# A change to a kernel

A Trainium2 kernel in Tile. Each change is traced through the code before it is run; then its result is given, and at the end why.

## The inputs

The reference program's inputs, by name, type and shape:

~~~text
L0_attn_a_x: float32 [2, 2048, 512]
L0_attn_a_W_rvk: float32 [1536, 512]
L0_attn_a_W_out: float32 [512, 512]
L0_attn_a_time_decay: float32 [512]
L0_attn_a_time_first: float32 [512]
L0_attn_b_in_proj_w: float32 [2048, 512]
L0_attn_b_conv_w: float32 [1024, 1, 4]
L0_attn_b_conv_b: float32 [1024]
L0_attn_b_x_proj_w: float32 [160, 1024]
L0_attn_b_dt_proj_w: float32 [1024, 128]
L0_attn_b_dt_proj_b: float32 [1024]
L0_attn_b_A_log: float32 [1024, 16]
L0_attn_b_D_param: float32 [1024]
L0_attn_b_out_proj_w: float32 [512, 1024]
L0_ffn_lut: float32 [16]
L0_ffn_gate_idx: int32 [1376, 512]
L0_ffn_up_idx: int32 [1376, 512]
L0_ffn_down_idx: int32 [512, 1376]
~~~

## The kernel

This version passes the check below.

~~~python
from contextlib import ExitStack
import concourse.bass as bass
import concourse.tile as tile
from concourse import mybir
from concourse.masks import make_identity
from concourse._compat import with_exitstack
F32 = mybir.dt.float32
I32 = mybir.dt.int32
AF = mybir.ActivationFunctionType
ALU = mybir.AluOpType
PSUM = bass.MemoryType.PSUM
DRAM = bass.MemoryType.DRAM
P = 128
NTOK = 4096
SEQ = 2048
C = 512
KC = C // P
FF = 1376
NF = (FF + P - 1) // P
NLUT = 16
DI = 1024
ND = DI // P
NS = 16
RK = 128
KCONV = 4
EPS = 1e-5
TA = 512
TB = 256
SLOTS = 32
NQ = NS // 4
TINY = 1e27
HUGE = 1e30
def rows(i):
    return min(P, FF - i * P)
class Line:
    def __init__(self):
        self.items = []
    def at(self, t, fn, *args):
        self.items.append((t, len(self.items), fn, args))
    def emit(self):
        for _, _, fn, args in sorted(self.items, key=lambda item: item[:2]):
            fn(*args)
@with_exitstack
def block_kernel(ctx: ExitStack, tc: tile.TileContext, a: dict, out: bass.AP):
    nc = tc.nc
    V, S, G, PE = nc.vector, nc.scalar, nc.gpsimd, nc.tensor
    const = ctx.enter_context(tc.tile_pool(name="const", bufs=1))
    dram = ctx.enter_context(tc.tile_pool(name="dram", bufs=1, space=DRAM))
    ident = const.tile([P, P], F32, name="ident")
    make_identity(nc, ident)
    mhalf = const.tile([P, 4], F32, name="mhalf")
    G.memset(mhalf, -0.5)
    lut = const.tile([P, NLUT], F32, name="lut")
    nc.sync.dma_start(lut, a["lut"].partition_broadcast(P))
    wff = [dram.tile([P, 3 * C], F32, name=f"wff{i}") for i in range(NF)]
    x1d = [dram.tile([TA, C], F32, name=f"x1d{i}") for i in range(NTOK // TA)]
    def layernorm_T(xt, n, xnT, small, new_xn, trp):
        st = small.tile([P, n, 6], F32, tag="st", name="st")
        mv = small.tile([P, n, 2], F32, tag="mv", name="mv")
        rs = small.tile([P, n, 1], F32, tag="rs", name="rs")
        for j in range(n):
            V.bn_stats(st[:, j, :], xt(j))
            V.bn_aggr(mv[:, j, :], st[:, j, :])
        G.tensor_scalar(rs, mv[:, :, 1:2], EPS, None, ALU.add)
        G.tensor_tensor(rs[:, :, 0], rs[:, :, 0], mhalf[:, :n], ALU.pow)
        for j in range(n):
            xn = new_xn()
            V.tensor_scalar(xn, xt(j), mv[:, j, 0:1], rs[:, j, :], ALU.subtract, ALU.mult)
            tr = trp.tile([P, KC, P], F32, tag="mm", name="tr")
            for k in range(KC):
                PE.transpose(tr[:, k, :], xn[:, k * P : (k + 1) * P], ident)
            S.copy(xnT[:, :, j * P : (j + 1) * P], tr)
    with ExitStack() as pa:
        wpool = pa.enter_context(tc.tile_pool(name="a_w", bufs=1))
        xp = pa.enter_context(tc.tile_pool(name="a_x", bufs=2))
        xnp = pa.enter_context(tc.tile_pool(name="a_xn", bufs=2))
        small = pa.enter_context(tc.tile_pool(name="a_small", bufs=2))
        carp = pa.enter_context(tc.tile_pool(name="a_car", bufs=2))
        wk = pa.enter_context(tc.tile_pool(name="a_wk", bufs=11))
        lp = pa.enter_context(tc.tile_pool(name="a_lut", bufs=1))
        mmp = pa.enter_context(tc.tile_pool(name="a_mm", bufs=5, space=PSUM))
        lkp = pa.enter_context(tc.tile_pool(name="a_lk", bufs=3, space=PSUM))
        wcol = wpool.tile([P, KC], F32, name="wcol")
        ucol = wpool.tile([P, KC], F32, name="ucol")
        nc.sync.dma_start(wcol, a["time_decay"])
        nc.sync.dma_start(ucol, a["time_first"])
        S.activation(wcol, wcol, AF.Exp)
        V.tensor_scalar(wcol, wcol, -1.0, None, ALU.mult)
        wu = wpool.tile([P, KC], F32, name="wu")
        nwu = wpool.tile([P, KC], F32, name="nwu")
        V.tensor_tensor(wu, wcol, ucol, ALU.add)
        V.tensor_scalar(nwu, wu, -1.0, None, ALU.mult)
        wrvk = wpool.tile([P, KC, 3 * C], F32, name="wrvk")
        wout = wpool.tile([P, KC, C], F32, name="wout")
        def load_x(i):
            xt = xp.tile([P, TA // P, C], F32, tag="x", name="x")
            nc.sync.dma_start(
                xt, a["x"][i * TA : (i + 1) * TA, :].rearrange("(j p) c -> p j c", p=P)
            )
            return xt
        first = load_x(0)
        for k in range(KC):
            nc.sync.dma_start(wrvk[:, k, :], a["w_rvk"][k * P : (k + 1) * P, :])
        nc.sync.dma_start(wout, a["w_out"].rearrange("(k p) d -> p k d", p=P))
        poly = wpool.tile([P, NLUT], I32, name="poly")
        V.tensor_copy(poly, lut.bitcast(I32))
        for k in range(4):
            half = poly.rearrange("p (a t b) -> p a t b", t=2, b=1 << k)
            V.tensor_tensor(half[:, :, 1, :], half[:, :, 1, :], half[:, :, 0, :], ALU.bitwise_xor)
        def lookup(i):
            def it(name, bufs=1):
                return lp.tile([P, 3 * C], I32, tag=name, name=name, bufs=bufs)
            ix = it("ix", 2)
            nc.sync.dma_start(ix, a["idx"][i])
            m = [it(f"m{k}") for k in range(4)]
            for k in range(4):
                V.tensor_scalar(m[k], ix, 31 - k, 31, ALU.logical_shift_left,
                                ALU.arith_shift_right)
            m01 = it("m01")
            V.tensor_tensor(m01, m[0], m[1], ALU.bitwise_and)
            def low(to, hi):
                c = [poly[:, 4 * hi + i : 4 * hi + i + 1] for i in range(4)]
                V.tensor_scalar(to, m[0], c[1], c[0], ALU.bitwise_and, ALU.bitwise_xor)
                V.scalar_tensor_tensor(to, m[1], c[2], to, ALU.bitwise_and, ALU.bitwise_xor)
                V.scalar_tensor_tensor(to, m01, c[3], to, ALU.bitwise_and, ALU.bitwise_xor)
            g, t = it("g"), it("t", 2)
            low(t, 3)
            V.tensor_tensor(t, t, m[2], ALU.bitwise_and)
            low(g, 2)
            V.tensor_tensor(t, t, g, ALU.bitwise_xor)
            V.tensor_tensor(t, t, m[3], ALU.bitwise_and)
            low(g, 1)
            V.tensor_tensor(g, g, m[2], ALU.bitwise_and)
            V.tensor_tensor(t, t, g, ALU.bitwise_xor)
            low(g, 0)
            V.tensor_tensor(t, t, g, ALU.bitwise_xor)
            nc.sync.dma_start(wff[i], t.bitcast(F32))
        BF16 = mybir.dt.bfloat16
        rest = wpool.tile([P, NLUT], F32, name="rest")
        wide = wpool.tile([P, NLUT], F32, name="wide")
        V.tensor_copy(rest, lut)
        pieces = wpool.tile([P, 3, NLUT, P], BF16, name="pieces")
        for q in range(3):
            piece = wpool.tile([P, NLUT], BF16, name=f"piece{q}")
            V.tensor_copy(piece, rest)
            V.tensor_copy(wide, piece)
            V.tensor_tensor(rest, rest, wide, ALU.subtract)
            for j in range(NLUT):
                S.activation(pieces[:, q, j, :], ident, AF.Copy, scale=wide[:, j : j + 1])
        def lookup_pe(i):
            ix = lp.tile([P, 3 * C], I32, tag="ix", name="ix", bufs=2)
            nc.sync.dma_start(ix, a["idx"][i])
            ixb = lp.tile([P, 3 * C], BF16, tag="ixb", name="ixb", bufs=1)
            S.copy(ixb, ix)
            w = [lkp.tile([P, C], F32, tag="lk", name="lk") for _ in range(3)]
            for j in range(NLUT):
                one = lp.tile([P, 3 * C], BF16, tag="one", name="one", bufs=3)
                V.tensor_scalar(one, ixb, float(j), None, ALU.is_equal)
                for q in range(3):
                    for b in range(3):
                        PE.matmul(w[b], lhsT=pieces[:, q, j, :], rhs=one[:, b * C : (b + 1) * C],
                                  start=(j == 0 and q == 0), stop=(j == NLUT - 1 and q == 2))
            t = lp.tile([P, 3 * C], I32, tag="t", name="t", bufs=2)
            for b in range(3):
                S.copy(t.bitcast(F32)[:, b * C : (b + 1) * C], w[b])
            nc.sync.dma_start(wff[i], t.bitcast(F32))
        nchunk = NTOK // TA
        car = None
        for ci in range(nchunk):
            xt = first if ci == 0 else load_x(ci)
            xnT = xp.tile([P, KC, TA], F32, tag="xnT", name="xnT")
            layernorm_T(lambda j: xt[:, j, :], TA // P, xnT, small,
                        lambda: xnp.tile([P, C], F32, tag="xn", name="xn"), mmp)
            yT = xp.tile([P, KC, TA], F32, tag="yT", name="yT", bufs=1)
            for c in range(KC):
                def proj(which):
                    ps = mmp.tile([P, TA], F32, tag="mm", name="ps")
                    lo = which * C + c * P
                    for k in range(KC):
                        PE.matmul(ps, lhsT=wrvk[:, k, lo : lo + P], rhs=xnT[:, k, :],
                                  start=(k == 0), stop=(k == KC - 1))
                    return ps
                def t(name):
                    return wk.tile([P, TA], F32, tag="wk", name=name)
                k_ps, r_ps, v_ps = proj(2), proj(0), proj(1)
                w1 = wcol[:, c : c + 1]
                er = t("er")
                S.activation(er, r_ps, AF.Exp, scale=-1.0)
                st3 = wk.tile([P, 3, TA + 1], F32, tag="opq", name="opq", bufs=2)
                o, pp, qq = (st3[:, d, :] for d in range(3))
                if ci % (SEQ // TA) == 0:
                    V.memset(o[:, 0:1], -1e38)
                    V.memset(pp[:, 0:1], 0.0)
                    V.memset(qq[:, 0:1], 0.0)
                else:
                    S.copy(st3[:, :, 0], car[:, :, c])
                if c == 0:
                    nxt = carp.tile([P, 3, KC], F32, tag="car", name="car")
                old, new = slice(0, TA), slice(1, TA + 1)
                V.tensor_tensor_scan(o[:, new], w1.to_broadcast([P, TA]), k_ps, o[:, 0:1],
                                     ALU.add, ALU.max)
                e = t("e")
                V.scalar_tensor_tensor(e, o[:, old], w1, k_ps, ALU.add, ALU.subtract)
                a2, aa = (mmp.tile([P, TA], F32, tag="mm", name=n) for n in ("a2", "aa"))
                b2, bb, aaS = t("b2"), t("bb"), t("aaS")
                S.activation(b2, e, AF.Relu)
                S.activation(b2, b2, AF.Exp, scale=-1.0)
                S.activation(a2, e, AF.Relu, scale=-1.0)
                S.activation(a2, a2, AF.Exp, scale=-1.0)
                S.activation(bb, e, AF.Relu, bias=nwu[:, c : c + 1])
                S.activation(bb, bb, AF.Exp, scale=-1.0)
                S.activation(aaS, e, AF.Relu, bias=wu[:, c : c + 1], scale=-1.0)
                S.activation(aaS, aaS, AF.Exp, scale=-1.0)
                S.copy(aa, aaS)
                bv, vb = t("bv"), t("vb")
                V.tensor_tensor(bv, b2, v_ps, ALU.mult)
                V.tensor_tensor(vb, bb, v_ps, ALU.mult)
                V.tensor_tensor_scan(pp[:, new], a2, bv, pp[:, 0:1], ALU.mult, ALU.add)
                V.tensor_tensor_scan(qq[:, new], a2, b2, qq[:, 0:1], ALU.mult, ALU.add)
                S.copy(nxt[:, :, c], st3[:, :, TA])
                G.tensor_tensor(aaS, aaS, pp[:, old], ALU.mult)
                G.tensor_tensor(vb, aaS, vb, ALU.add)
                V.tensor_tensor(aa, aa, qq[:, old], ALU.mult)
                V.tensor_tensor(aa, aa, bb, ALU.add)
                V.scalar_tensor_tensor(aa, er, 1.0, aa, ALU.add, ALU.mult)
                V.reciprocal(aa, aa)
                V.tensor_tensor(yT[:, c, :], vb, aa, ALU.mult)
            car = nxt
            for j in range(TA // P):
                po = mmp.tile([P, C], F32, tag="mm", name="po")
                for k in range(KC):
                    PE.matmul(po, lhsT=yT[:, k, j * P : (j + 1) * P], rhs=wout[:, k, :],
                              start=(k == 0), stop=(k == KC - 1))
                V.tensor_tensor(xt[:, j, :], xt[:, j, :], po, ALU.add)
            nc.sync.dma_start(x1d[ci].rearrange("(j p) c -> p j c", p=P), xt)
            for i in range(NF * ci // nchunk, NF * (ci + 1) // nchunk):
                (lookup_pe if i % 2 else lookup)(i)
    with ExitStack() as pb:
        NWS, LEAD = 18, 8.0
        wpool = pb.enter_context(tc.tile_pool(name="b_w", bufs=1))
        xp = pb.enter_context(tc.tile_pool(name="b_x", bufs=8))
        wsp = pb.enter_context(tc.tile_pool(name="b_ws", bufs=NWS))
        tp = pb.enter_context(tc.tile_pool(name="b_T", bufs=4))
        hp = pb.enter_context(tc.tile_pool(name="b_h", bufs=7))
        up = pb.enter_context(tc.tile_pool(name="b_u", bufs=2))
        dp = pb.enter_context(tc.tile_pool(name="b_d", bufs=2))
        dbp = pb.enter_context(tc.tile_pool(name="b_db", bufs=6))
        accp = pb.enter_context(tc.tile_pool(name="b_acc", bufs=10))
        bcp = pb.enter_context(tc.tile_pool(name="b_bc", bufs=2))
        sgp = pb.enter_context(tc.tile_pool(name="b_sg", bufs=3))
        wk = pb.enter_context(tc.tile_pool(name="b_wk", bufs=2))
        small = pb.enter_context(tc.tile_pool(name="b_small", bufs=2))
        bcd_p = pb.enter_context(tc.tile_pool(name="b_bcd", bufs=2, space=DRAM))
        mmp = pb.enter_context(tc.tile_pool(name="b_mm", bufs=5, space=PSUM))
        dap = pb.enter_context(tc.tile_pool(name="b_dA", bufs=3, space=PSUM))
        cw = wpool.tile([P, ND, KCONV], F32, name="cw")
        cb = wpool.tile([P, ND], F32, name="cb")
        dtb = wpool.tile([P, ND], F32, name="dtb")
        dcol = wpool.tile([P, ND], F32, name="dcol")
        acol = wpool.tile([P, ND, NS], F32, name="acol")
        for tl, nm in ((cw, "conv_w"), (cb, "conv_b"), (dtb, "dt_b"), (dcol, "D"), (acol, "A_log")):
            nc.sync.dma_start(tl, a[nm])
        S.activation(acol, acol, AF.Exp)
        V.tensor_scalar(acol, acol, -1.0, -1.0 / TINY, ALU.mult, ALU.min)
        hst = wpool.tile([P, ND, NS], F32, name="hst")
        h0 = wpool.tile([P, ND, NS], F32, name="h0")
        G.memset(hst, 0.0)
        cst = wpool.tile([P, ND, KCONV - 1], F32, name="cst")
        wxp = wpool.tile([P, ND, RK + 2 * NS], F32, name="wxp")
        wdt = wpool.tile([P, DI], F32, name="wdt")
        nc.sync.dma_start(wxp, a["x_proj"].rearrange("(k p) d -> p k d", p=P))
        nc.sync.dma_start(wdt, a["dt_proj"])
        nchunk = NTOK // TB
        NJ = TB // P
        AT = dict(total=0.33, y=0.8, decay=1.21, grow=2.09, fold=1.06, gates=(2.16, 2.45, 25.66,
                  27.84), front=(5.83, 5.99, 7.39, 7.89), f2=(8.76, 8.77, 12.81, 14.35, 15.01,
                  16.17), f1=(21.25, 21.73, 22.74, 24.29, 28.1, 26.05), f2d=16.73, f1d=29.27,
                  x=10.88, step0=20.93, step1=9.71, step=2.01, exp=0.09, log=1.5, fix=1.99, du=2.95,
                  carry=3.37, zero=4.03, proj=1.94, frontln=2.97, f2ln=5.36, f1ln=18.5, store=23.2,
                  taps=1.25, conv=0.16, unit=1.77, add=0.71, silu=-0.26, hT=0.34, scale=0.37,
                  turn=1.08, gsilu=0.28)
        line = Line()
        xs = {}
        def mm(name="ps"):
            return mmp.tile([P, 2, TB], F32, tag="mm", name=name)
        class Stream:
            def __init__(self):
                self.wanted = []
            def piece(self, first, last, src):
                box = {}
                self.wanted.append((first, len(self.wanted), last, src, box))
                return box
            def lay(self):
                self.wanted.sort(key=lambda p: p[:2])
                free = []
                for n, (first, _, last, src, box) in enumerate(self.wanted):
                    t = first - LEAD
                    if n >= NWS:
                        t = max(t, max(free[: n - NWS + 1]) + 0.001)
                    assert t < first, (n, t, first)
                    free.append(last)
                    line.at(t, self.load, src, box)
            def load(self, src, box):
                box["w"] = wsp.tile([P, C], F32, tag="w", name="w")
                nc.sync.dma_start(box["w"], src)
        stream = Stream()
        def load_x(ci):
            xs[ci] = []
            for j in range(NJ):
                x1 = xp.tile([P, C], F32, tag="x", name="x")
                r = (ci * TB + j * P) % TA
                nc.sync.dma_start(x1, x1d[(ci * TB + j * P) // TA][r : r + P, :])
                xs[ci].append(x1)
        def store_x(ci):
            for j in range(NJ):
                r = ci * TB + j * P
                nc.sync.dma_start(out[r : r + P, :], xs[ci][j])
            del xs[ci]
        def ln(t, ci, box):
            def stats():
                box["xnT"] = tp.tile([P, KC, TB], F32, tag="xnT", name="xnT")
                st = small.tile([P, NJ, 6], F32, tag="st", name="st")
                mv = small.tile([P, NJ, 2], F32, tag="mv", name="mv")
                rs = small.tile([P, NJ, 1], F32, tag="rs", name="rs")
                for j in range(NJ):
                    V.bn_stats(st[:, j, :], xs[ci][j])
                    V.bn_aggr(mv[:, j, :], st[:, j, :])
                G.tensor_scalar(rs, mv[:, :, 1:2], EPS, None, ALU.add)
                G.tensor_tensor(rs[:, :, 0], rs[:, :, 0], mhalf[:, :NJ], ALU.pow)
                nrs = small.tile([P, NJ, 1], F32, tag="nrs", name="nrs")
                G.tensor_scalar(nrs, rs, -1.0, None, ALU.mult)
                box["mv"], box["rs"], box["nrs"] = mv, rs, nrs
            def scale(j):
                box["xn", j] = wk.tile([P, C], F32, tag="xn", name="xn")
                nm = small.tile([P, 1], F32, tag=f"nm{j}", name="nm")
                S.activation(nm, box["mv"][:, j, 0:1], AF.Copy, scale=box["nrs"][:, j, :])
                S.activation(box["xn", j], xs[ci][j], AF.Identity, bias=nm, scale=box["rs"][:, j, :])
            def turn(j):
                tr = mmp.tile([P, KC, P], F32, tag="mm", name="tr")
                for k in range(KC):
                    PE.transpose(tr[:, k, :], box["xn", j][:, k * P : (k + 1) * P], ident)
                S.copy(box["xnT"][:, :, j * P : (j + 1) * P], tr)
            line.at(t, stats)
            for j in range(NJ):
                line.at(t + AT["scale"] + 0.1 * j, scale, j)
                line.at(t + AT["turn"] + 0.1 * j, turn, j)
        def residual(t, dt, ci, n, lhsT, src):
            po = []
            w = [stream.piece(t + dt * i, t + dt * i + 0.01, src(i)) for i in range(n)]
            def first():
                for j in range(NJ):
                    po.append(mmp.tile([P, C], F32, tag="mm", name="po"))
            def one(i):
                lw = lhsT(i)
                m = lw.shape[0]
                for j in range(NJ):
                    PE.matmul(po[j], lhsT=lw[:, j * P : (j + 1) * P], rhs=w[i]["w"][:m],
                              start=(i == 0), stop=(i == n - 1))
            def add(j):
                V.tensor_tensor(xs[ci][j], xs[ci][j], po[j], ALU.add)
            line.at(t, first)
            for i in range(n):
                line.at(t + dt * i + 0.005, one, i)
            for j in range(NJ):
                line.at(t + dt * n + AT["add"] + 0.15 * j, add, j)
        def feed_forward(t_ln, times, td, dtd, ci):
            box, hT, ps = {}, {}, {}
            ln(t_ln, ci, box)
            def product(w, m, to):
                w = w["w"].rearrange("p (k f) -> p k f", k=KC)
                for k in range(KC):
                    PE.matmul(to[:m], lhsT=w[:, k, :m], rhs=box["xnT"][:, k, :],
                              start=(k == 0), stop=(k == KC - 1))
            def half(i, j, w):
                if i + 1 < NF:
                    ps[i, j] = mm("pgu"[j : j + 2])
                    for n in range(2):
                        product(w[n], P, ps[i, j][:, n, :])
                else:
                    if j == 0:
                        ps[i, 0] = ps[i, 1] = mm()
                    product(w[0], rows(i), ps[i, j][:, j, :])
            def gate(i):
                h = hp.tile([P, 2, TB], F32, tag="hT", name="hT")
                hT[i], hT[i + 1] = h[: rows(i), 0, :], h[:, 1, :]
                if i + 1 < NF:
                    S.activation(h, ps[i, 0], AF.Silu)
                else:
                    m = rows(i)
                    S.activation(h[:m, 0, :], ps[i, 0][:m, 0, :], AF.Silu)
                ps[i, "h"] = h
            def close(i):
                h = ps[i, "h"]
                if i + 1 < NF:
                    V.tensor_tensor(h, h, ps[i, 1], ALU.mult)
                else:
                    m = rows(i)
                    V.tensor_tensor(h[:m, 0, :], h[:m, 0, :], ps[i, 0][:m, 1, :], ALU.mult)
            for i, ti in zip(range(0, NF, 2), times):
                d = 0.65 if i + 1 < NF else 0.3
                for j in range(2):
                    tj = ti + d * j
                    w = [stream.piece(tj, tj + 0.01, wff[i + n][:, j * C : (j + 1) * C])
                         for n in range(min(2, NF - i))]
                    line.at(tj + 0.005, half, i, j, w)
                line.at(ti + d + AT["silu"], gate, i)
                line.at(ti + 2 * d + AT["hT"], close, i)
            residual(td, dtd, ci, NF, lambda i: hT[i], lambda i: wff[i][:, 2 * C :])
        def front(t_ln, times, tx, ci, box):
            ln(t_ln, ci, box)
            xin, ps = {}, {}
            def product(cp, w):
                ps[cp] = mm()
                for j in range(2):
                    wj = w[j]["w"].rearrange("p (k f) -> p k f", k=KC)
                    for k in range(KC):
                        PE.matmul(ps[cp][:, j, :], lhsT=wj[:, k, :], rhs=box["xnT"][:, k, :],
                                  start=(k == 0), stop=(k == KC - 1))
            def copy(cp):
                two = slice(2 * cp, 2 * cp + 2)
                x = xin[cp] = wk.tile([P, 2, TB + KCONV - 1], F32, tag="xin", name="xin")
                if ci % (SEQ // TB) == 0:
                    G.memset(x[:, :, : KCONV - 1], 0.0)
                else:
                    S.copy(x[:, :, : KCONV - 1], cst[:, two, :])
                S.copy(x[:, :, KCONV - 1 :], ps[cp])
                S.copy(cst[:, two, :], x[:, :, TB:])
                for j in range(2):
                    c = 2 * cp + j
                    S.activation(ps[cp][:, j, :], ps[cp][:, j, :], AF.Identity,
                                 bias=cb[:, c : c + 1], scale=cw[:, c, KCONV - 1 : KCONV])
            def taps(cp, j):
                c = 2 * cp + j
                for i in range(KCONV - 1):
                    V.scalar_tensor_tensor(ps[cp][:, j, :], xin[cp][:, j, i : i + TB],
                                           cw[:, c, i : i + 1], ps[cp][:, j, :], ALU.mult, ALU.add)
            def unit(cp):
                if cp == 0:
                    box["u"] = up.tile([P, ND, TB], F32, tag="u", name="u")
                S.activation(box["u"][:, 2 * cp : 2 * cp + 2, :], ps[cp], AF.Silu)
            for cp, tp_ in enumerate(times):
                w = [stream.piece(tp_, tp_ + 0.01, a["in_proj"][2 * cp + j]) for j in range(2)]
                line.at(tp_ + 0.005, product, cp, w)
                line.at(tp_ + AT["conv"], copy, cp)
                for j in range(2):
                    line.at(tp_ + AT["taps"] + 0.35 * j, taps, cp, j)
                line.at(tp_ + AT["unit"], unit, cp)
            def x_product():
                p2 = mm()
                for j, (lo, m) in enumerate(((0, RK), (RK, 2 * NS))):
                    for c in range(ND):
                        PE.matmul(p2[:m, j, :], lhsT=wxp[:, c, lo : lo + m], rhs=box["u"][:, c, :],
                                  start=(c == 0), stop=(c == ND - 1))
                bcs = wk.tile([2 * NS, TB], F32, tag="bcs", name="bcs", bufs=1)
                S.copy(bcs, p2[: 2 * NS, 1, :])
                box["dtl"] = wk.tile([P, TB], F32, tag="dtl", name="dtl")
                S.copy(box["dtl"], p2[:, 0, :])
                box["bcd"] = bcd_p.tile([2 * NS, TB], F32, tag="bcd", name="bcd")
                nc.sync.dma_start(box["bcd"], bcs)
            line.at(tx, x_product)
        def step_size(t, box, half):
            ps, w1, lt = {}, {}, {}
            def product(q):
                if q == 0:
                    box["dl", half] = dp.tile([P, 4, TB], F32, tag="dl", name="dl")
                    box["du", half] = dp.tile([P, 4, TB], F32, tag="du", name="du")
                dl = box["dl", half]
                ps[q] = mm()
                for j in range(2):
                    c = 4 * half + 2 * q + j
                    PE.matmul(ps[q][:, j, :], lhsT=wdt[:, c * P : (c + 1) * P], rhs=box["dtl"],
                              start=True, stop=True)
                for j in range(2):
                    c = 4 * half + 2 * q + j
                    S.activation(dl[:, 2 * q + j, :], ps[q][:, j, :], AF.Relu, bias=dtb[:, c : c + 1])
                    S.activation(ps[q][:, j, :], ps[q][:, j, :], AF.Abs, bias=dtb[:, c : c + 1])
            def grow(q):
                S.activation(ps[q], ps[q], AF.Exp, scale=-1.0)
                w1[q] = wk.tile([P, 2, TB], F32, tag="w1", name="w1")
                S.activation(w1[q], ps[q], AF.Identity, bias=1.0)
            def log(q):
                lt[q] = wk.tile([P, 2, TB], F32, tag="lt", name="lt")
                S.activation(lt[q], w1[q], AF.Ln)
            def correct(q):
                V.scalar_tensor_tensor(ps[q], w1[q], 1.0, ps[q], ALU.subtract, ALU.subtract)
                V.tensor_tensor(lt[q], lt[q], ps[q], ALU.subtract)
            def close(q):
                two = slice(2 * q, 2 * q + 2)
                dl, du = box["dl", half], box["du", half]
                G.tensor_tensor(dl[:, two, :], dl[:, two, :], lt[q], ALU.add)
                G.tensor_tensor(du[:, two, :], dl[:, two, :],
                                box["u"][:, 4 * half + 2 * q : 4 * half + 2 * q + 2, :], ALU.mult)
            def carry(q):
                for j in range(2):
                    c = 4 * half + 2 * q + j
                    S.activation(h0[:, c, :], acol[:, c, :], AF.Exp,
                                 scale=box["dl", half][:, 2 * q + j, 0:1])
            def cut(q):
                c = 4 * half + 2 * q
                G.tensor_tensor(h0[:, c : c + 2, :], h0[:, c : c + 2, :], hst[:, c : c + 2, :], ALU.mult)
                G.memset(box["dl", half][:, 2 * q : 2 * q + 2, 0:1], HUGE)
            for q in range(2):
                tq = t + AT["step"] * q
                line.at(tq, product, q)
                line.at(tq + AT["exp"], grow, q)
                line.at(tq + AT["log"], log, q)
                line.at(tq + AT["fix"], correct, q)
                line.at(tq + AT["du"], close, q)
                line.at(tq + AT["carry"], carry, q)
                line.at(tq + AT["zero"], cut, q)
        def scan(t, gates, ci, box):
            y, sg, bs, cs, db, wi, acc = {}, {}, {}, {}, {}, {}, {}
            def load(half, q):
                for w, to in ((0, bs), (1, cs)):
                    b = to[half, q] = bcp.tile([P, 4, TB], F32, tag=f"bc{w}", name=f"bc{w}")
                    r = w * NS + 4 * q
                    nc.sync.dma_start(b, box["bcd"][r : r + 4, :].partition_broadcast(P))
            def gate(cp, w):
                ps = mm()
                for j in range(2):
                    wj = w[j]["w"].rearrange("p (k f) -> p k f", k=KC)
                    for k in range(KC):
                        PE.matmul(ps[:, j, :], lhsT=wj[:, k, :], rhs=box["xnT"][:, k, :],
                                  start=(k == 0), stop=(k == KC - 1))
                wi[cp] = ps
            def unit(cp):
                sg[cp] = sgp.tile([P, 2, TB], F32, tag="sg", name="sg")
                S.activation(sg[cp], wi[cp], AF.Silu)
            def grow(half, q, c4):
                d = db[half, q, c4] = dbp.tile([P, 4, TB], F32, tag="db", name="db")
                G.tensor_tensor(d, box["du", half][:, c4, :].unsqueeze(1).to_broadcast([P, 4, TB]),
                                bs[half, q], ALU.mult)
                if ci % (SEQ // TB):
                    G.tensor_tensor(d[:, :, 0], d[:, :, 0],
                                    h0[:, 4 * half + c4, 4 * q : 4 * q + 4], ALU.add)
            def decay(half, q, c4, m):
                h = db[half, q, c4, m] = dap.tile([P, 2, TB], F32, tag="dA", name="h")
                for n in range(2):
                    col = 4 * q + 2 * m + n
                    S.activation(h[:, n, :], box["dl", half][:, c4, :], AF.Exp,
                                 scale=acol[:, 4 * half + c4, col : col + 1])
            def run(half, q, c4, m):
                h, d = db[half, q, c4, m], db[half, q, c4]
                two = slice(2 * m, 2 * m + 2)
                def flat(x):
                    return x.rearrange("p n t -> p (n t)")
                V.tensor_tensor_scan(flat(h), flat(h), flat(d[:, two, :]), 0.0, ALU.mult, ALU.add)
                V.tensor_tensor(d[:, two, :], h, cs[half, q][:, two, :], ALU.mult)
                c, col = 4 * half + c4, 4 * q + 2 * m
                V.tensor_copy(hst[:, c, col : col + 2], h[:, :, TB - 1])
            def fold(half, q, c4):
                d, k = db[half, q, c4], (half, q // 2, c4)
                G.tensor_tensor(d[:, 0:2, :], d[:, 0:2, :], d[:, 2:4, :], ALU.add)
                if q % 2 == 0:
                    acc[k] = accp.tile([P, TB], F32, tag="acc", name="acc")
                else:
                    G.tensor_tensor(d[:, 0, :], d[:, 0, :], acc[k], ALU.add)
                G.tensor_tensor(acc[k], d[:, 0, :], d[:, 1, :], ALU.add)
            def total(half, cp):
                y[cp] = mm("y")
                for j in range(2):
                    for n in range(2):
                        PE.matmul(y[cp][:, j, :], lhsT=ident, rhs=acc[half, n, 2 * cp + j - 4 * half],
                                  start=(n == 0), stop=(n == 1))
            def close(cp):
                for j in range(2):
                    c = 2 * cp + j
                    V.scalar_tensor_tensor(y[cp][:, j, :], box["u"][:, c, :], dcol[:, c : c + 1],
                                           y[cp][:, j, :], ALU.mult, ALU.add)
                V.tensor_tensor(box["u"][:, 2 * cp : 2 * cp + 2, :], sg[cp], y[cp], ALU.mult)
            for half in range(2):
                th = t + half * SLOTS / 2
                for cp in (2 * half, 2 * half + 1):
                    tg = gates[cp]
                    w = [stream.piece(tg, tg + 0.01, a["in_proj"][ND + 2 * cp + j]) for j in range(2)]
                    line.at(tg + 0.005, gate, cp, w)
                    line.at(tg + AT["gsilu"], unit, cp)
                    line.at(th + SLOTS / 2 + AT["total"] + 2.0 * (cp % 2), total, half, cp)
                    line.at(th + SLOTS / 2 + AT["y"] + 2.0 * (cp % 2), close, cp)
                for q in range(NQ):
                    line.at(th + 4 * q - 4.0, load, half, q)
                    for c4 in range(4):
                        s, k = th + 4 * q + c4, (half, q, c4)
                        line.at(s - AT["grow"], grow, *k)
                        for m in range(2):
                            line.at(s - AT["decay"] + 0.5 * m, decay, *k, m)
                            line.at(s + 0.5 * m, run, *k, m)
                        line.at(s + AT["fold"], fold, *k)
        def project(t, dt, ci, box):
            residual(t, dt, ci, ND, lambda c: box["u"][:, c, :],
                     lambda c: a["out_proj"][c * P : (c + 1) * P, :])
        boxes = {}
        for w in range(-2, nchunk + 1):
            t = SLOTS * w
            if 0 <= w < nchunk:
                scan(t, [t + g - 3.0 * (w == 0 and g < 5) for g in AT["gates"]], w, boxes[w])
                step_size(t + (AT["step1"] if w > 0 else -6.0), boxes[w], 1)
            if w > 0:
                project(t + AT["proj"], 0.32, w - 1, boxes[w - 1])
                feed_forward(t + AT["f2ln"], [t + f for f in AT["f2"]], t + AT["f2d"], 0.33, w - 1)
                line.at(t + AT["store"], store_x, w - 1)
            if w == 0:
                line.at(t - 1.0, load_x, 1)
                feed_forward(t - 0.5, [t + 1.2 + 1.31 * i for i in range(6)], t + 8.4, 0.33, 1)
            if -1 <= w < nchunk - 1:
                boxes[w + 1] = {}
                late = 8.7 if w == 0 else 0.0
                front(t + AT["frontln"] + 1.15 * late, [t + f + late for f in AT["front"]], t + AT["x"] + late, w + 1,
                      boxes[w + 1])
                step_size(t + AT["step0"], boxes[w + 1], 0)
            if w != -1 and w + 2 < nchunk:
                line.at(t + 18.0, load_x, w + 2)
                feed_forward(t + AT["f1ln"], [t + f for f in AT["f1"]], t + AT["f1d"], 0.33, w + 2)
        stream.lay()
        with tc.manual_schedule():
            line.emit()
def kernel(**inputs):
    import numpy as np
    import concourse.bacc as bacc
    from concourse.bass_utils import run_bass_kernel_spmd
    def get(name):
        return np.asarray(inputs[name])
    def slices(v, n):
        v = np.pad(v, ((0, 0), (0, n * P - v.shape[1])))
        v = v.reshape(v.shape[0] // P, P, n, P).transpose(2, 1, 0, 3)
        return v.reshape(n, P, -1)
    def cols(v):
        v = v.reshape(v.shape[0] // P, P, *v.shape[1:])
        return np.swapaxes(v, 0, 1)
    x = get("L0_attn_a_x")
    arrays = {
        "x": x.reshape(NTOK, C),
        "w_rvk": get("L0_attn_a_W_rvk").T,
        "w_out": get("L0_attn_a_W_out").T,
        "time_decay": cols(get("L0_attn_a_time_decay")),
        "time_first": cols(get("L0_attn_a_time_first")),
        "in_proj": slices(get("L0_attn_b_in_proj_w").T, 2 * ND),
        "conv_w": cols(get("L0_attn_b_conv_w").reshape(DI, KCONV)),
        "conv_b": cols(get("L0_attn_b_conv_b")),
        "x_proj": get("L0_attn_b_x_proj_w").T,
        "dt_proj": get("L0_attn_b_dt_proj_w").T,
        "dt_b": cols(get("L0_attn_b_dt_proj_b")),
        "A_log": cols(get("L0_attn_b_A_log")),
        "D": cols(get("L0_attn_b_D_param")),
        "out_proj": get("L0_attn_b_out_proj_w").T,
        "lut": get("L0_ffn_lut").reshape(1, NLUT),
        "idx": np.concatenate(
            [slices(get("L0_ffn_gate_idx").T, NF), slices(get("L0_ffn_up_idx").T, NF),
             np.pad(get("L0_ffn_down_idx").T, ((0, NF * P - FF), (0, 0))).reshape(NF, P, C)],
            axis=2,
        ),
    }
    nc = bacc.Bacc("TRN2", target_bir_lowering=False, num_devices=1)
    given, args = {}, {}
    for name, v in arrays.items():
        v = np.ascontiguousarray(v)
        given[f"in_{name}"] = v
        args[name] = nc.dram_tensor(
            f"in_{name}", v.shape, mybir.dt.from_np(v.dtype), kind="ExternalInput"
        ).ap()
    out = nc.dram_tensor("out_x", (NTOK, C), F32, kind="ExternalOutput").ap()
    with tile.TileContext(nc) as tc:
        block_kernel(tc, args, out)
    r = run_bass_kernel_spmd(nc, [given], core_ids=[0])
    return r.results[0]["out_x"].reshape(x.shape)
~~~

## The check

Each version is built for the chip and then run in the instruction-level simulator with its race detector on. The run must end, and the outputs must be finite and agree with the reference within bounds. A version can fail by a data race, a semaphore race, a deadlock, NaN or inf, wrong values, a read of memory that it has not written, or a refusal by the build. The simulator fills memory that was never written with NaN and refuses most reads of bytes that still belong to an earlier tile. Tile gives a tile its slot at its first write; tiles of one tag take their slots in the order in which the code first writes them, while other ready work may be reordered; a deadlock over slots is found when the kernel is built. The race detector takes semaphore waits and drains, with what follows from them, as order. Queue order serves between TensorE's matmuls and transposes, except in the row-tile case below; on another engine it does not order a compute instruction's write after an earlier compute instruction's read, whatever the distance. It also counts as data races, when nothing orders them, two engines on one PSUM bank and 32-partition quadrant, reads included; two matmuls from different row tiles of one tiling mode into one bank and quadrant; and two Pool instructions in which different Q7 cores both read or both write the same 16 partitions, the cores being counted from each operand's start partition. A wait on an engine's compute instruction covers its earlier compute instructions. Most reads of SBUF or PSUM bytes last written under another tensor's name are refused, padding included.

## Change 1, to the kernel above

~~~diff
--- before.py
+++ after.py
@@ -118,6 +118,7 @@
                                 ALU.arith_shift_right)
             m01 = it("m01")
             V.tensor_tensor(m01, m[0], m[1], ALU.bitwise_and)
+            yield
             def low(to, hi):
                 c = [poly[:, 4 * hi + i : 4 * hi + i + 1] for i in range(4)]
                 V.tensor_scalar(to, m[0], c[1], c[0], ALU.bitwise_and, ALU.bitwise_xor)
@@ -125,13 +126,16 @@
                 V.scalar_tensor_tensor(to, m01, c[3], to, ALU.bitwise_and, ALU.bitwise_xor)
             g, t = it("g"), it("t", 2)
             low(t, 3)
+            yield
             V.tensor_tensor(t, t, m[2], ALU.bitwise_and)
             low(g, 2)
             V.tensor_tensor(t, t, g, ALU.bitwise_xor)
+            yield
             V.tensor_tensor(t, t, m[3], ALU.bitwise_and)
             low(g, 1)
             V.tensor_tensor(g, g, m[2], ALU.bitwise_and)
             V.tensor_tensor(t, t, g, ALU.bitwise_xor)
+            yield
             low(g, 0)
             V.tensor_tensor(t, t, g, ALU.bitwise_xor)
             nc.sync.dma_start(wff[i], t.bitcast(F32))
@@ -160,10 +164,58 @@
                     for b in range(3):
                         PE.matmul(w[b], lhsT=pieces[:, q, j, :], rhs=one[:, b * C : (b + 1) * C],
                                   start=(j == 0 and q == 0), stop=(j == NLUT - 1 and q == 2))
+                yield
             t = lp.tile([P, 3 * C], I32, tag="t", name="t", bufs=2)
             for b in range(3):
                 S.copy(t.bitcast(F32)[:, b * C : (b + 1) * C], w[b])
             nc.sync.dma_start(wff[i], t.bitcast(F32))
+        def feed_forward():
+            nj = TB // P
+            x1 = x1d[0][:TB, :].rearrange("(j p) c -> p j c", p=P)
+            xt = lp.tile([P, nj, C], F32, tag="fx", name="fx")
+            nc.sync.dma_start(xt, x1)
+            xnT = lp.tile([P, KC, TB], F32, tag="fT", name="fT")
+            layernorm_T(lambda j: xt[:, j, :], nj, xnT, small,
+                        lambda: xnp.tile([P, C], F32, tag="xn", name="xn"), mmp)
+            yield
+            po = [lkp.tile([P, C], F32, tag="lk", name="po") for _ in range(nj)]
+            last = None
+            def down():
+                i, h, w = last
+                for j in range(nj):
+                    PE.matmul(po[j], lhsT=h[: rows(i), j * P : (j + 1) * P],
+                              rhs=w[: rows(i), 2 * C :], start=(i == 0), stop=(i == NF - 1))
+            for i in range(NF):
+                w = lp.tile([P, 3 * C], I32, tag="ix", name="w", bufs=2).bitcast(F32)
+                nc.sync.dma_start(w, wff[i])
+                gu = lkp.tile([P, 2, TB], F32, tag="lk", name="gu")
+                for d in range(2):
+                    wd = w[:, d * C : (d + 1) * C].rearrange("p (k f) -> p k f", k=KC)
+                    for k in range(KC):
+                        PE.matmul(gu[: rows(i), d, :], lhsT=wd[:, k, : rows(i)], rhs=xnT[:, k, :],
+                                  start=(k == 0), stop=(k == KC - 1))
+                if last:
+                    down()
+                yield
+                h = lp.tile([P, TB], F32, tag="fh", name="fh", bufs=2)
+                S.activation(h[: rows(i)], gu[: rows(i), 0, :], AF.Silu)
+                V.tensor_tensor(h[: rows(i)], h[: rows(i)], gu[: rows(i), 1, :], ALU.mult)
+                last = i, h, w
+            down()
+            for j in range(nj):
+                V.tensor_tensor(xt[:, j, :], xt[:, j, :], po[j], ALU.add)
+            nc.sync.dma_start(x1, xt)
+        lots = [(lookup, range(0, NF, 2), 5, 0, 27), (lookup_pe, range(1, NF, 2), 16, 0, 28)]
+        lots = [((s for i in part for s in how(i)), n * len(part), lo, hi) for how, part, n, lo, hi in lots]
+        lots.append((feed_forward(), NF + 1, 28, 31))
+        def put(block):
+            for steps, n, lo, hi in lots:
+                if lo <= block < hi:
+                    for _ in range(n * (block - lo) // (hi - lo), n * (block + 1 - lo) // (hi - lo)):
+                        next(steps, None)
+                if block == hi - 1:
+                    for _ in steps:
+                        pass
         nchunk = NTOK // TA
         car = None
         for ci in range(nchunk):
@@ -225,6 +277,7 @@
                 V.scalar_tensor_tensor(aa, er, 1.0, aa, ALU.add, ALU.mult)
                 V.reciprocal(aa, aa)
                 V.tensor_tensor(yT[:, c, :], vb, aa, ALU.mult)
+                put(KC * ci + c)
             car = nxt
             for j in range(TA // P):
                 po = mmp.tile([P, C], F32, tag="mm", name="po")
@@ -233,8 +286,6 @@
                               start=(k == 0), stop=(k == KC - 1))
                 V.tensor_tensor(xt[:, j, :], xt[:, j, :], po, ALU.add)
             nc.sync.dma_start(x1d[ci].rearrange("(j p) c -> p j c", p=P), xt)
-            for i in range(NF * ci // nchunk, NF * (ci + 1) // nchunk):
-                (lookup_pe if i % 2 else lookup)(i)
     with ExitStack() as pb:
         NWS, LEAD = 18, 8.0
         wpool = pb.enter_context(tc.tile_pool(name="b_w", bufs=1))
@@ -278,7 +329,7 @@
                   x=10.88, step0=20.93, step1=9.71, step=2.01, exp=0.09, log=1.5, fix=1.99, du=2.95,
                   carry=3.37, zero=4.03, proj=1.94, frontln=2.97, f2ln=5.36, f1ln=18.5, store=23.2,
                   taps=1.25, conv=0.16, unit=1.77, add=0.71, silu=-0.26, hT=0.34, scale=0.37,
-                  turn=1.08, gsilu=0.28)
+                  turn=1.08, g1ln=-0.5, g1=1.2, g1s=1.31, late=8.7, step1a=-6.0, gsilu=0.28)
         line = Line()
         xs = {}
         def mm(name="ps"):
@@ -344,9 +395,9 @@
             for j in range(NJ):
                 line.at(t + AT["scale"] + 0.1 * j, scale, j)
                 line.at(t + AT["turn"] + 0.1 * j, turn, j)
-        def residual(t, dt, ci, n, lhsT, src):
-            po = []
-            w = [stream.piece(t + dt * i, t + dt * i + 0.01, src(i)) for i in range(n)]
+        def residual(times, ci, lhsT, src):
+            po, n = [], len(times)
+            w = [stream.piece(t, t + 0.01, src(i)) for i, t in enumerate(times)]
             def first():
                 for j in range(NJ):
                     po.append(mmp.tile([P, C], F32, tag="mm", name="po"))
@@ -358,11 +409,11 @@
                               start=(i == 0), stop=(i == n - 1))
             def add(j):
                 V.tensor_tensor(xs[ci][j], xs[ci][j], po[j], ALU.add)
-            line.at(t, first)
-            for i in range(n):
-                line.at(t + dt * i + 0.005, one, i)
+            line.at(times[0], first)
+            for i, t in enumerate(times):
+                line.at(t + 0.005, one, i)
             for j in range(NJ):
-                line.at(t + dt * n + AT["add"] + 0.15 * j, add, j)
+                line.at(times[-1] + 0.33 + AT["add"] + 0.15 * j, add, j)
         def feed_forward(t_ln, times, td, dtd, ci):
             box, hT, ps = {}, {}, {}
             ln(t_ln, ci, box)
@@ -405,7 +456,7 @@
                     line.at(tj + 0.005, half, i, j, w)
                 line.at(ti + d + AT["silu"], gate, i)
                 line.at(ti + 2 * d + AT["hT"], close, i)
-            residual(td, dtd, ci, NF, lambda i: hT[i], lambda i: wff[i][:, 2 * C :])
+            residual([td + dtd * i for i in range(NF)], ci, lambda i: hT[i], lambda i: wff[i][:, 2 * C :])
         def front(t_ln, times, tx, ci, box):
             ln(t_ln, ci, box)
             xin, ps = {}, {}
@@ -586,29 +637,32 @@
                             line.at(s - AT["decay"] + 0.5 * m, decay, *k, m)
                             line.at(s + 0.5 * m, run, *k, m)
                         line.at(s + AT["fold"], fold, *k)
-        def project(t, dt, ci, box):
-            residual(t, dt, ci, ND, lambda c: box["u"][:, c, :],
+        def project(times, ci, box):
+            residual(times, ci, lambda c: box["u"][:, c, :],
                      lambda c: a["out_proj"][c * P : (c + 1) * P, :])
         boxes = {}
-        for w in range(-2, nchunk + 1):
+        for w in range(-1, nchunk + 1):
             t = SLOTS * w
             if 0 <= w < nchunk:
                 scan(t, [t + g - 3.0 * (w == 0 and g < 5) for g in AT["gates"]], w, boxes[w])
-                step_size(t + (AT["step1"] if w > 0 else -6.0), boxes[w], 1)
+                step_size(t + (AT["step1"] if w > 0 else AT["step1a"]), boxes[w], 1)
             if w > 0:
-                project(t + AT["proj"], 0.32, w - 1, boxes[w - 1])
+                project([t + AT["proj"] + 0.32 * i for i in range(ND)], w - 1, boxes[w - 1])
                 feed_forward(t + AT["f2ln"], [t + f for f in AT["f2"]], t + AT["f2d"], 0.33, w - 1)
                 line.at(t + AT["store"], store_x, w - 1)
             if w == 0:
-                line.at(t - 1.0, load_x, 1)
-                feed_forward(t - 0.5, [t + 1.2 + 1.31 * i for i in range(6)], t + 8.4, 0.33, 1)
+                line.at(t + AT["g1ln"] - 1.0, load_x, 1)
+                feed_forward(t + AT["g1ln"], [t + AT["g1"] + AT["g1s"] * i for i in range(6)],
+                             t + AT["g1"] + 5.5 * AT["g1s"], 0.33, 1)
             if -1 <= w < nchunk - 1:
                 boxes[w + 1] = {}
-                late = 8.7 if w == 0 else 0.0
+                late = AT["late"] if w == 0 else 0.0
                 front(t + AT["frontln"] + 1.15 * late, [t + f + late for f in AT["front"]], t + AT["x"] + late, w + 1,
                       boxes[w + 1])
                 step_size(t + AT["step0"], boxes[w + 1], 0)
-            if w != -1 and w + 2 < nchunk:
+            if w == -1:
+                line.at(t + AT["frontln"] - 3.0, load_x, 0)
+            if w >= 0 and w + 2 < nchunk:
                 line.at(t + 18.0, load_x, w + 2)
                 feed_forward(t + AT["f1ln"], [t + f for f in AT["f1"]], t + AT["f1d"], 0.33, w + 2)
         stream.lay()
~~~

### Trace

1. The diff, hunk by hunk.
- `lookup` gains four `yield`s and becomes a generator. Its tags are `ix`, `m0`..`m3`, `m01`, `g`, `t`.
- `lookup_pe` gains one `yield` per `j`. Its tags are `ix`, `ixb`, `one`, `t`, and PSUM tag `lk`.
- A phase-A `feed_forward` is new, with tags `fx`, `fT`, `fh`, `ix`, `lk`, `mm`, and `xn`, `st`, `mv`, `rs` through `layernorm_T`. It reads `wff` and rewrites `x1d[0][:TB]`.
- `lots` and `put` are new and drive the generators. `put(KC * ci + c)` is called per block, and the old per-chunk calls are removed.
- `AT` gains keys, and `residual` and `project` take lists of times.
- The main loop starts at -1, with `load_x(0)` at w = -1.

2. SBUF in phase A, in bytes per partition.
- Constants: about 608. `a_w`: 45472. `a_x`: 16384 + 16384 + 8192 = 40960. `a_xn`: 4096. `a_small`: 320. `a_car`: 128. `a_wk`: 22528 + 12352 = 34880.
- `a_lut` was 73728. It gains `fx` 4096, `fT` 4096 and `fh` 2 x 1024, giving 83968 with the tags of both `lookup` and `lookup_pe` counted.
- The total is 210432, against 208 KiB = 212992, which the Trainium skill's SBUF page gives as approximately usable. It fits by about 2,400 bytes. PSUM stays at 5 + 3 = 8 banks.

3. Does the new `feed_forward` run out of `lk` or `ix` slots?
- Iteration 0 writes `gu0`, and the Silu and multiply read it after the yield. Iteration 1 writes `gu1`, then `down()` writes `po[0]` and `po[1]`, so three banks are live. `gu2` follows the reads of `gu1`.
- For `ix`, `w0` is last read by `down()` in iteration 1, before `w2` is loaded. Two slots suffice.
- For `h` two likewise suffice. At i = 10, `rows(10)` = 96, and every read is cut to 96.
- Taken alone, this generator makes progress.

4. Values and PSUM flags in `feed_forward`.
- `gu[:, 0, :]` completes all four k before the `start` of `gu[:, 1, :]`. The PSUM page says that `first_mm` clears bits and not data, so half 0 survives.
- `po` tiles have banks of their own across the eleven accumulations.
- `x1d[0]` is written after block 3 and read from block 28. Its new rows are read by `load_x(0)` in phase B, with a tracked dependency through DRAM.
- At w = -1, `front` takes chunk 0 already updated, as the removed w = -2 trip arranged. `residual` with `times[-1] + 0.33` equals the old end for the feed-forwards; for `project` it moves the add by 0.01.

5. Which function does each generator call? The line is `lots = [((s for i in part for s in how(i)), n * len(part), lo, hi) for how, part, n, lo, hi in lots]`.
- A Python generator expression evaluates only its outermost iterable, `part`, when it is made. `how(i)` is evaluated when the generator is advanced, and `how` is the comprehension's variable, shared by both trips.
- The first `next` comes in `put`, after the list is complete, when `how` holds its last value, `lookup_pe`.
- So the first generator walks 0, 2, .., 10 with `lookup_pe`, and the second walks 1, 3, .., 9 with `lookup_pe`. `lookup` is never called.
- The values would not suffer, since both functions write the same table entries. The counts do change: the first lot has 6 x 16 = 96 yields against a planned 30 steps, and the drain at block 26 takes the rest.

6. What do two interleaved `lookup_pe` runs need? Name the even one E and the odd one O.
- At block 0, E gets 30 * 1 // 27 = 1 step and O gets 80 * 1 // 28 = 2 steps.
- E's step: load `ix`, write `ixb`, write `one` for j = 0, and the matmuls that first write its three `w`. Then it yields.
- O's steps: load `ix`, `S.copy(ixb, ix)`, `one` for j = 0, matmuls into its own three `w`, then j = 1.
- At block 1, E gets 60 // 27 - 1 = 1 step (j = 1) and O gets 160 // 28 - 2 = 3 steps (j = 2, 3, 4).
- `ixb` has `bufs=1`, `lk` has 3 slots and `one` has 3.

7. Can O's `ixb` get its slot?
- E's `ixb` is read by `V.tensor_scalar(one, ixb, float(j), ...)` for j = 0..15, so it is released only after E's j = 15.
- O's `ixb` must wait for that, and O's first `one` reads O's `ixb`.
- E's `one` for j = 1 comes after O's `one` tiles in the code. Tiles of one tag are first written in code order, so E's j = 1 stands behind O's j = 0.
- The ring is: E's `one` j = 1 waits for O's `one` j = 0, which waits for O's `ixb`, which waits for E's `one` j = 15, which follows E's j = 1.

8. Could reordering of other ready work open the ring?
- E's later masks are not free to pass O's, because they share tag `one`. No instruction outside the ring releases `ixb`.
- A second ring exists through `lk`. E's three `w` stay live until the copies after j = 15, so O's three `w` cannot be placed. O's blocked `one` tiles would then fill the three `one` slots ahead of E's j = 2.
- The drain at block 26 comes later in the code and does not help.

9. Remaining places.
- Had `lookup` really been called, its `m`, `m01` and `g` would have a single user each, and `t` with two slots would hold one live tile from each lot. That is not what executes.
- Phase B's changes are mostly naming, and `stream.lay` reserves from the same kind of list.

10. Weighing. The slot cycle is fixed by the code order at blocks 0 and 1 and does not depend on the schedule. It should appear while the kernel is built, before any value or race can be judged. The tight SBUF sum fits and ranks far below it. The forecast is a deadlock over slots, caused by the late binding of `how`.

Verdict before the run: it deadlocks (chance of passing: 4 in 100).

### Result

The version deadlocked.

~~~text
DeadlockException: Deadlock detected!
Tile ixb_324 (needed by I-325, InstTensorCopy from kernel.py::158) is waiting for a slot of tag 'ixb' (without tag= or offset=, a tile's tag is its name) of pool 'a_lut' (bufs=1); all of that tag's slots are held by ixb_306.
Tile ix_1536 (needed by I-1537, InstDMACopy from kernel.py::156) is waiting for a slot of tag 'ix' (without tag= or offset=, a tile's tag is its name) of pool 'a_lut' (bufs=2); all of that tag's slots are held by ix_322, ix_896.
If the tiles on a line above must be live at the same time, raise bufs= for their tag or give some of them another tag.
  line 716, in kernel: with tile.TileContext(nc) as tc:
~~~

## Trying a fix

Steps 5 to 7 found it. Holder ixb_306 is E's single ixb, and ixb_324, needed by I-325 at line 158, is O's. That stalled copy keeps ix_322, so with ix_896 also held, ix_1536 waits. Each lot must bind its own function at creation.

~~~diff
--- before.py
+++ after.py
@@ -207,5 +207,5 @@
             nc.sync.dma_start(x1, xt)
         lots = [(lookup, range(0, NF, 2), 5, 0, 27), (lookup_pe, range(1, NF, 2), 16, 0, 28)]
-        lots = [((s for i in part for s in how(i)), n * len(part), lo, hi) for how, part, n, lo, hi in lots]
+        lots = [((s for run in map(how, part) for s in run), n * len(part), lo, hi) for how, part, n, lo, hi in lots]
         lots.append((feed_forward(), NF + 1, 28, 31))
         def put(block):
~~~

The outermost iterable map(how, part) is evaluated at once, so even entries use lookup and only one lookup_pe is live. Then ixb, one and lk have one user, ix is read within its step, and t needs two slots at most. The planned five steps against four yields merely end early. The remaining risks are the roughly 2,400 spare bytes, the new feed_forward, never yet run, and phase B's moved times; each traces cleanly, so passing is likely. Chance of passing: 88 in 100.

The patched version gave wrong values.

~~~text
output 0 (2, 2048, 512): relative error 1.936e-01 (under 2e-2 is asked for); farthest at (0, 253, 435): -33.48185729980469 for -12.26944351196289
~~~

### A second try, on top of the first

The deadlock is gone, and a second fault that it hid shows. Token 253 is row block j = 1 of chunk 0. The new residual places its add at times[-1] + 0.33 + AT["add"] + 0.15 * j. For project that is 1.94 + 7 * 0.32 + 0.33 + 0.71 + 0.15 = 5.37, but the next layernorm's stats stands at f2ln = 5.36 and reads xs[ci][1]. Formerly 1.94 + 8 * 0.32 + 0.86 gave 5.36, a tie up to rounding. The feed-forward's statistics thus miss the out_proj residual for j = 1, while scale at 5.83 reads the updated rows. Step 4 saw the 0.01 and not its effect. The repair must put the add before the statistics. Changing 0.33 to 0.31 does so without moving any PSUM allocation, as shifting f2ln would.

~~~diff
--- before.py
+++ after.py
@@ -414,5 +414,5 @@
                 line.at(t + 0.005, one, i)
             for j in range(NJ):
-                line.at(times[-1] + 0.33 + AT["add"] + 0.15 * j, add, j)
+                line.at(times[-1] + 0.31 + AT["add"] + 0.15 * j, add, j)
         def feed_forward(t_ln, times, td, dtd, ci):
             box, hT, ps = {}, {}, {}
~~~

Project's second add now falls at 5.35, before the statistics and well after its last matmul at 4.185. The feed-forward adds move 0.02 earlier, still after their matmuls: 12.875 against the front at 12.975 for chunk 1, 33.74 against 34.97 for later chunks, 21.20 against the store at 23.2. Banks are only released sooner, so no slot cycle should arise. A further hidden error in the phase-A feed_forward is the remaining risk. Chance of passing: 93 in 100.

The patched version passed the check.

The run confirms both repairs together, in the simulator (neither was run on a chip). The patch cures both faults and keeps the change's interleaving. It gives up only the exact end times: every residual add of phase B, `project`'s included, stands 0.02 earlier than in the change. Moving `f2ln` past 5.37 is another place to mend. The first forecast's "each traces cleanly" was false: phase B's moved add stood at 5.37, behind statistics at 5.36.

## Why change 1 failed

Two rules decide the case. Python evaluates only the outermost iterable of a generator expression at once. Tiles of one tag are first written in code order, a stated rule of the check. Before the change each `lookup_pe(i)` ran to its end in one call, so `ixb` with `bufs=1` never had two open users.

The second fault is one of order in the program itself. `Line.emit` sorts by time and then by insertion, and Tile's dependencies follow the order in which instructions are issued. A read issued before the add correctly gets the old value, and Tile makes the add wait for that read, so no race is reported. The old `project` end came to 5.36, level with `f2ln` up to rounding. An exact tie goes to the add, because `project` is entered before `feed_forward`.

On a chip. The build stops while the instructions are being ordered, so no program exists and nothing reaches a chip.

The trace in hindsight. The forecast of a deadlock was right, and by the real cause. Step 5 decided it; steps 6 and 7 followed the first blocks to the tag that the message names, and their step counts hold.

The second ring in step 8, over `lk`, is not in the message; with one `lookup_pe` open at a time it is absent from the patched version.

The trace missed the second fault. Step 4 noted that the `project` add moves by 0.01 but did not compare it with the next event, and step 9 called phase B's changes mostly naming. Step 4 was also wrong that the feed-forwards keep their old end: at w = 0 the down products start at 1.2 + 5.5 * 1.31 = 8.405 in place of 8.4, so chunk 1's adds moved by 0.005, without harm. The wrong values came from that move, as the passing run after the one-line repair bears out. The passing run also built, so the tight SBUF total of step 2 was no obstacle.

To carry over. When straight-line helpers become interleaved generators, check which function each one really calls once it is advanced, late-bound names included. Then check that every tile held across a `yield` still has a slot when a second copy of the same helper is open. Where a sorted timeline sets the program order, compare every moved time, however small the move, with the events next to it that touch the same data.
